# A change to a kernel

A Trainium2 kernel in raw Bass. Each change is traced through the code before it is run; then its result is given, and at the end why.

## The inputs

From the reference program:

~~~python
kernel_name = 'mk_metaformer_d4_conv_nchw256_r4_1cf09a'
~~~

The reference program's inputs, by name, type and shape:

~~~text
x: float32 [16, 64, 16, 16]
L0_conv_conv_up_w: float32 [32, 64, 3, 3]
L0_conv_conv_up_b: float32 [32]
L0_conv_centroids: float32 [32, 64]
L0_conv_upfc_w: float32 [64, 2048]
L0_conv_upfc_b: float32 [64]
L0_conv_t1_w: float32 [64, 128, 1, 1]
L0_conv_t1_b: float32 [64]
L0_conv_t2_w: float32 [64, 64, 1, 1]
L0_conv_t2_b: float32 [64]
L0_ffn_attention_mask: float32 [8, 1, 1, 1024]
L0_ffn_wr: float32 [64, 1]
L0_ffn_br: float32 [1]
L0_ffn_w1: float32 [64, 256]
L0_ffn_b1: float32 [256]
L0_ffn_w2: float32 [256, 64]
L0_ffn_b2: float32 [64]
L1_conv_w1: float32 [32, 64]
L1_conv_w2: float32 [64, 32]
L1_conv_w_enc: float32 [1, 64]
L1_conv_b_enc: float32 [1]
L1_ffn_gate_w: float32 [64, 16]
L1_ffn_gate_b: float32 [16]
L1_ffn_w1: float32 [16, 64, 128]
L1_ffn_w2: float32 [16, 64, 128]
L1_ffn_w3: float32 [16, 128, 64]
L2_conv_wq: float32 [128, 64]
L2_conv_wdw: float32 [64, 1, 3, 3]
L2_conv_wpw: float32 [256, 64]
L2_conv_wout: float32 [64, 128]
L2_conv_bout: float32 [64]
L2_ffn_Wr: float32 [64, 8]
L2_ffn_br: float32 [8]
L2_ffn_ln_g: float32 [8, 64]
L2_ffn_ln_b: float32 [8, 64]
L2_ffn_W1: float32 [8, 64, 256]
L2_ffn_b1: float32 [8, 256]
L2_ffn_W2: float32 [8, 256, 64]
L2_ffn_b2: float32 [8, 64]
L3_conv_w: float32 [64, 64, 3, 3]
L3_ffn_Wr: float32 [64, 8]
L3_ffn_br: float32 [8]
L3_ffn_W1: float32 [8, 64, 128]
L3_ffn_b1: float32 [8, 128]
L3_ffn_W2: float32 [8, 128, 64]
L3_ffn_b2: float32 [8, 64]
L3_ffn_gamma: float32 [64]
L3_ffn_beta: float32 [64]
~~~

## The kernel

This version passes the check below. Parts that the changes do not touch are left out, as marked.

~~~python
from contextlib import ExitStack, contextmanager
import concourse.bass as bass
from concourse import mybir
F32 = mybir.dt.float32
F32R = mybir.dt.float32r
I32 = mybir.dt.int32
ALU = mybir.AluOpType
ACT = mybir.ActivationFunctionType
X_AXIS = mybir.AxisListType.X
P = 128
B, C, H, W = 16, 64, 16, 16
PIX = H * W
TOK = B * PIX
NT = TOK // P
G = 4
TG = NT // G
BG = B // G
QG = BG // 2
CHUNK = 512
NCHUNK = TOK // CHUNK
# ... lines 21 to 24 left out
TOPK0 = PIX // 2 - 1
E1, H1 = 16, 128
E2, H2 = 8, 256
E3, H3 = 8, 128
HEADS, DH = 8, 16
INNER = HEADS * DH
def build(nc, a, out):
    ctx = ExitStack()
    with ctx:
        SIZE = dict(all=75 * 1024, early=79 * 1024, gated=52 * 1024)
        BASE = dict(all=(nc.sbuf_base + 31) // 32 * 32)
# ... lines 36 to 45 left out
        def sb(name, shape, dt=F32, region="all"):
            size = 4
            for d in shape[1:]:
                size *= d
            at = BASE[region] + used[region]
            used[region] += (size + 31) // 32 * 32
            assert used[region] <= SIZE[region], (name, region, used[region])
            place[name] = at
            return nc.alloc_sbuf_tensor_at(name, shape, dt, offset=at)
# ... lines 55 to 75 left out
        ps = ctx.enter_context(nc.psum_tensor("ps", [P, 8, 512], F32))
        ident = sb("ident", [P, P])
        ones = sb("ones", [P, P])
# ... lines 79 to 81 left out
        X = sb("X", [P, NT, C])
        XIN = sb("XIN", [P, B // 2, PIX])
        U = sb("U", [P, NT, C])
# ... lines 85 to 88 left out
        tokP = over("tokP", "tokT", [P, TOK // 2])
# ... lines 90 to 105 left out
        convT = [sb(f"convT{i}", [P, 2, PIX], region="early") for i in range(2)]
# ... lines 107 to 137 left out
        mlp_hid = [sb(f"mlp_hid{i}", [P, 2, PIX], region="early") for i in range(2)]
        mlp_out = [sb(f"mlp_out{i}", [P, 2, PIX], region="early") for i in range(2)]
# ... lines 140 to 146 left out
        wl = sb("wl", [B, PIX], region="early")
        wm = sb("wm", [P, NT])
        tk = sb("tk", [B, PIX + 1], region="early")
        m8 = sb("m8", [B, 8], region="early")
        ffn_hid = [sb(f"ffn_hid{i}", [P, 2, CHUNK], region="hg") for i in range(2)]
        ffn_hid += [sb(f"ffn_hid{i + 2}", [P, 2, CHUNK], region="early") for i in range(2)]
        ffn_outT = [sb(f"ffn_outT{i}", [P, CHUNK], region="early") for i in range(2)]
# ... lines 154 to 174 left out
        disp_rows = sb("disp_rows", [P, CHUNK], region="mid")
        disp_all = sb("disp_all", [P, 2, E1 // 4, CHUNK], region="mid")
        disp_dram = [nc.dram_tensor(f"disp_dram{ne}", [NCHUNK, ne, CHUNK], F32).ap() for ne in (E1, E2)]
        r8 = [sb(f"r8{i}", [P, NT], region="mid") for i in range(8)]
        act_buf = [sb(f"act_buf{i}", [P, CHUNK], region="mid") for i in range(2)]
        hid_buf = [sb(f"hid_buf{i}", [P, CHUNK], region="mid") for i in range(4)]
        hid_buf += [tok_split[i][:, :, :, :].rearrange("p t h c -> p (t h c)").bitcast(F32)[:, j * CHUNK:(j + 1) * CHUNK]
                for i in range(2) for j in range(2)]
        out_acc = sb("out_acc", [P, CHUNK], region="mid")
# ... lines 184 to 188 left out
        route1 = [route(XIN[:, :, :], HT, E1), route(U[:, :, :], HT, E1)]
        route2 = [route(U[:, :, :], NT, E2)]
# ... lines 191 to 199 left out
        dw_out = sb("dw_out", [P, G, CHUNK], region="mid")
        dw_diag = sb("dw_diag", [P, 9, P], region="mid")
        tap_prod = [sb(f"tap_prod{i}", [P, CHUNK], region="mid") for i in range(2)]
# ... lines 203 to 234 left out
        sc_hi = sb("sc_hi", [C, 1], F32R, region="mid")
        nsc = [sb(f"nsc{i}", [C, 1], region="mid") for i in range(2)]
        cw_t = sb("cw_t", [P, 9, C], region="last")
        conv_copy = [sb(f"conv_copy{i}", [P, 2, PIX], region="last") for i in range(2)]
        wr_8 = sb("wr_8", [P, E3], region="last")
        br_8 = sb("br_8", [B, E3], region="last")
        gam = sb("gam", [P, C], region="last")
        bet = sb("bet", [P, C], region="last")
        w1_8raw = sb("w1_8raw", [P, E3, H3], region="last")
        w2_8 = sb("w2_8", [P, E3, C], region="last")
        b1_8 = sb("b1_8", [E3, H3], region="last")
# ... lines 246 to 251 stand in the diff
        dia = sb("dia", [B, B, 2, 2], region="last")
        hotT = sb("hotT", [E3, 2, B], region="last")
        dwT = sb("dwT", [E3, B], region="last")
        pow8 = sb("pow8", [P, 8])
        placed = sb("placed", [P, 2 * B], region="last")
        packed_f = sb("packed_f", [P, 4], region="last")
        packed = sb("packed", [P, 4], I32, region="last")
        wsel = sb("wsel", [P, 2 * B], region="last")
        b1u = sb("b1u", [P, 2, B], region="last")
        b2u = sb("b2u", [P, B // 2], region="last")
        w1_pick = [sb(f"w1_pick{i}", [P, 2, H3], region="last") for i in range(2)]
        w2_pick = [sb(f"w2_pick{i}", [P, C], region="last") for i in range(8)]
        gelu_buf = [hid_buf[i // 2][:, (i % 2) * PIX:(i % 2 + 1) * PIX] for i in range(8)]
        sum_copy = [sb(f"sum_copy{i}", [P, PIX], region="last") for i in range(2)]
# ... lines 266 to 286 left out
        vlink, plink = vchain.link, pchain.link
# ... lines 288 to 318 left out
        def consts_pool(pool):
# ... lines 320 to 322 left out
            pool.memset(ones[:, :], 1.0).then_inc(s["consts"], 1)
            for n in range(8):
                pool.memset(pow8[:, n:n + 1], float(E3 ** n))
# ... lines 326 to 330 left out
        s_cu, s_t, s_fc = [[sem(f"w_{part}_{step}") for step in ("ps", "copied")] for part in ("cu", "t", "fc")]
        def keep_clock(pe, bank, count, tile=None):
            tile = ones if tile is None else tile
            for _ in range(count):
                pe.matmul(ps[:, bank, 0:P], tile[:, :], tile[:, :], start=True, stop=True)
        def xt_tensor(pe):
            pe.wait_ge(s["ident"], 1)
            keep_clock(pe, 2, 5, ident)
# ... lines 339 to 343 left out
        def xt_scalar(act):
            for g in range(G):
                act.wait_ge(s["xt_ps"], g + 1)
                act.activation(X[:, g * TG:(g + 1) * TG, :].rearrange("p t c -> p (t c)"), ps[:, 4 + g, :],
                               ACT.Copy).then_inc(s["xt_done"], 1)
        def w0_tensor(pe):
# ... lines 350 to 359 left out
            keep_clock(pe, 2, 11, ident)
# ... lines 361 to 366 left out
        def w0_scalar(act):
            act.wait_ge(s_cu[0], 1)
            src = ps[0:C, 0, 0:9 * K0].rearrange("p (t k) -> p t k", k=K0)
            for h in range(2):
                last = act.activation(w_cu_t[h * C:(h + 1) * C, :, :], src, ACT.Copy)
            last.then_inc(s_cu[1], 1)
            act.wait_ge(s_t[0], 1)
            for h in range(2):
                act.activation(t1a_t[h * C:(h + 1) * C, :], ps[0:C, 1, 0:C], ACT.Copy)
                act.activation(t1b[:, h, :], ps[0:C, 1, C:2 * C], ACT.Copy)
                act.activation(t2_t[h * C:(h + 1) * C, :], ps[0:C, 1, 2 * C:3 * C], ACT.Copy)
                last = act.activation(centT[h * C:(h + 1) * C, :], ps[0:C, 1, 3 * C:3 * C + K0], ACT.Copy)
            last.then_inc(s_t[1], 1)
        def fc_scalar(act):
            act.wait_ge(s_fc[0], 1)
            act.activation(fcT[:, :, :].rearrange("p j c -> p (j c)"), ps[:, 2:4, :].rearrange("p a b -> p (a b)"),
                           ACT.Copy).then_inc(s_fc[1], 1)
        def ln_stats(dve, g, src, ready):
# ... lines 385 to 390 left out
            dve.tensor_tensor(mean_diff[:, t0:t1_], st[:, :, 1], st[:, :, 4], ALU.subtract)
# ... lines 392 to 417 left out
        def ln_norm(act, g, rstd_sem, u_sem, src=X, dst=None, by_dve=TG // 2):
            act.wait_ge(*rstd_sem(g + 1))
            for t in range(by_dve, TG):
                tt = g * TG + t
                last = act.activation(U[:, tt, :] if dst is None else dst[:, t, :], src[:, tt, :], ACT.Identity,
                                      bias=nmr[:, tt:tt + 1], scale=rstd[:, tt:tt + 1])
# ... lines 424 to 426 left out
        def chunk_stats(dve, i, src, ready, step):
# ... lines 428 to 433 left out
            elif step == 4:
                dve.tensor_tensor(mean2x[:, sl], st[:, :, 1], st[:, :, 4], ALU.add)
                dve.tensor_tensor(mean_diff[:, sl], st[:, :, 1], st[:, :, 4], ALU.subtract)
# ... lines 437 to 447 left out
        def chunk_norm(act, i, rstd_sem, u_sem, src=X, dst=U):
            act.wait_ge(*rstd_sem(i + 1))
            for t in range(4):
                one = bass.ds(i * 4 + t, 1)
                last = act.activation(dst[:, one, :], src[:, one, :], ACT.Identity, bias=nmr[:, one], scale=rstd[:, one])
            last.then_inc(u_sem.sem, 1)
        def ln_norm_vector(dve, g, rstd_sem, u_sem, src=X, dst=None, by_dve=TG // 2):
            if by_dve:
                dve.wait_ge(*rstd_sem(g + 1))
            for t in range(by_dve):
                tt = g * TG + t
                last = dve.tensor_scalar(U[:, tt, :] if dst is None else dst[:, t, :], src[:, tt, :], rstd[:, tt:tt + 1],
# ... lines 460 to 465 left out
        def split(dve, us, u, ready):
            vlink(dve.tensor_copy(us[:, :, 0, :], u))
            dve.tensor_tensor(us[:, :, 1, :], u, us[:, :, 0, :].bitcast(F32), ALU.subtract).then_inc(ready.sem, 1)
# ... lines 469 to 479 left out
        def pair(tile, t):
            return tile[:, t:t + 2, :].rearrange("p t c -> p (t c)")
        def half(i):
            return slice(i * C, (i + 1) * C)
        def c0_pool(pool):
# ... lines 485 to 490 left out
            def feature(g):
                pool.wait_ge(*m["c0_xc"](g + 1))
                pool.tensor_tensor(U[:, g * TG:(g + 1) * TG, :], tok_tmp[g % 2][:, :, :], bc(pow_out[:, g, 0, :], C),
# ... lines 494 to 499 left out
        def c0_vector(dve):
# ... lines 501 to 504 left out
            def stats(g):
# ... lines 506 to 510 left out
                vlink(dve.reciprocal(n2[:, sl], pow_in[:, g, 0, :]))
                vlink(dve.scalar_tensor_tensor(n2b[:, sl], var[:, sl], float(C), n2[:, sl], ALU.mult, ALU.mult))
# ... lines 513 to 524 left out
            def soft(g):
# ... lines 526 to 528 left out
                vlink(dve.tensor_reduce(logit[:, :, :], bank, X_AXIS, ALU.add))
                vlink(dve.tensor_reduce(R8[0][:, :], logit[:, :, :], X_AXIS, ALU.max))
                dve.tensor_tensor(logit_sub[:, :, :], logit[:, :, :], bc(R8[0][:, :], K0), ALU.subtract).then_inc(m["c0_sub"].sem, 1)
                dve.wait_ge(*m["c0_le"](g + 1))
                vlink(dve.tensor_reduce(R8[1][:, :], logit_exp[:, :, :], X_AXIS, ALU.add))
                vlink(dve.reciprocal(R8[2][:, :], R8[1][:, :]))
# ... lines 535 to 545 left out
        def c0_scalar(act):
            act.wait_ge(s["consts"], NCONST)
            wwait(act, "b_cu")
            def padded(g):
# ... lines 550 to 553 left out
                act.activation(dst[:, :, 1:1 + H, 1:1 + W], ps[:, 1, :].rearrange("p (q y x) -> p q y x", q=2, x=W),
                               ACT.Copy).then_inc(m["c0_xp"].sem, 1)
            def conv_out(g):
# ... lines 557 to 559 left out
                for r in range(2):
                    last = act.activation(convT[g % 2][:, r, :], ps[:, 2 + r, 0:PIX], ACT.Identity, bias=b_cu[:, :])
                last.then_inc(m["c0_cv"].sem, 1)
            def expo(g):
# ... lines 564 to 566 left out
                act.activation(logit_exp[:, :, :], logit_sub[:, :, :], ACT.Exp).then_inc(m["c0_le"].sem, 1)
            def feature(g):
                act.wait_ge(*m["c0_ft_ps"](g + 1))
                act.activation(tokP[:, g * CHUNK:(g + 1) * CHUNK], ps[:, 0, :], ACT.Copy).then_inc(m["c0_ft"].sem, 1)
# ... lines 571 to 579 left out
        def c0_tensor(pe):
            def units(g):
# ... lines 582 to 587 left out
                for i in range(4):
                    last = pe.transpose(ps[:, 1, i * P:(i + 1) * P], pair(unit[g % 2], 2 * i), ident[:, :])
                last.then_inc(m["c0_xt_ps"].sem, 1)
            def conv(g):
                xp = padded_pair[g % 2][:, :, :].rearrange("p q (y x) -> p q y x", x=PADW)
                if g == 0:
                    keep_clock(pe, 2, 2, ident)
# ... lines 595 to 597 left out
                for step in range(5):
                    for part in range(2):
# ... lines 600 to 603 left out
                        for q in range(2):
                            for r in range(2):
                                cols = slice((2 * q + part) * K0, (2 * q + part + 1) * K0)
                                last = pe.matmul(ps[cols, 2 + r, 0:PIX], w_cu_t[half(r), t, :],
                                                 xp[half(r), q, dy:dy + H, dx:dx + W], start=(step == 0), stop=(t in (4, 8)))
                last.then_inc(m["c0_cv_ps"].sem, 1)
            def logits_t(g):
# ... lines 611 to 614 left out
                keep_clock(pe, 6, 2, ident)
# ... lines 616 to 621 left out
            def pool_up(g):
# ... lines 623 to 625 left out
                for q in range(2):
                    at = slice((2 * g + q) * C, (2 * g + q + 1) * C)
                    for h in range(2):
                        t = 4 * q + 2 * h
                        pe.matmul(ps[:, 7, at], pair(unit[g % 2], t), pair(assign[g % 2], t), start=(h == 0), stop=(h == 1))
# ... lines 631 to 651 left out
        def u_vector(dve):
# ... lines 653 to 656 left out
            dve.tensor_reduce(blockmask[:, :], ident[:, :].rearrange("p (j k) -> p j k", k=K0), X_AXIS, ALU.add).then_inc(m["u_block"].sem, 1)
# ... lines 658 to 669 left out
            dve.reciprocal(inv, r).then_inc(m["u_inv"].sem, 1)
# ... lines 671 to 814 left out
        def ln_vector(dve, rstd_sem, u_sem, fs_sem, ps_sem, extra=None, by_dve=TG // 2):
            for g in range(G):
# ... lines 817 to 820 left out
                split(dve, tok_split[g % 2], U[:, sl, :], fs_sem)
# ... lines 822 to 839 left out
        def ln_scalar(act, rstd_sem, u_sem, ps_sem, ft_sem, first_wait=(), sums=None, by_dve=TG // 2):
            ln_norm(act, 0, rstd_sem, u_sem, by_dve=by_dve)
            for g in range(G):
# ... lines 843 to 847 left out
                for j in (2 * g, 2 * g + 1):
                    act.wait_ge(*ps_sem(j + 1))
                    if sums is None:
                        act.activation(tokT[:, j * CHUNK:(j + 1) * CHUNK], ps[:, j % 2, :], ACT.Copy).then_inc(ft_sem.sem, 1)
# ... lines 852 to 857 left out
        def f_pool(pool):
# ... lines 859 to 861 left out
            for g in range(G):
                sl = slice(g * TG, (g + 1) * TG)
                pool.tensor_tensor(X[:, sl, :], X[:, sl, :], U[:, sl, :], ALU.add).then_inc(m["f_u"].sem, 1)
        YB = (6, 5, 6, 5)
        F_BY_DVE = (0, 0, TG // 2, TG // 2)
        def f_vector(dve):
# ... lines 868 to 883 left out
            dve.scalar_tensor_tensor(tk[:, 0:PIX], tk[:, 0:PIX], -2.9e38, wl[:, :], ALU.is_le, ALU.mult).then_inc(m["f_mask"].sem, 1)
# ... lines 885 to 908 left out
        def f_scalar(act):
            def pairs(g):
                act.wait_ge(*m["f_ft_ps"](g + 1))
                act.activation(tokP[:, g * CHUNK:(g + 1) * CHUNK], ps[:, g % 2, :], ACT.Copy).then_inc(m["f_ft"].sem, 1)
# ... lines 913 to 920 left out
            def gelu(u):
                for r in range(2):
# ... lines 923 to 925 left out
                    act.activation(ffn_hid[u % 4][:, r, :], ps[:, HID0[u % 2] + r, :], ACT.Gelu_apprx_tanh,
                                   bias=b_f1[:, u % 2:u % 2 + 1]).then_inc(m["f_h"].sem, 1)
            def move(g):
# ... lines 929 to 931 left out
                act.activation(ffn_outT[g % 2][:, :], ps[:, 4, :], ACT.Identity, bias=b_f2[:, :]).then_inc(m["f_y"].sem, 1)
# ... lines 933 to 942 left out
        def f_tensor(pe):
# ... lines 944 to 975 left out
            def hidden(u):
                g, hc = u // 2, u % 2
                for r in range(2):
                    if u >= 2:
                        pe.wait_ge(*m["f_h"](2 * (u - 2) + r + 1))
                    pe.matmul(ps[:, HID0[u % 2] + r, :], f1_raw[half(r), hc * P:(hc + 1) * P],
                              tokP[half(r), g * CHUNK:(g + 1) * CHUNK], start=True, stop=True).then_inc(m["f_h_ps"].sem, 1)
# ... lines 983 to 1028 left out
        def v_consts(dve):
# ... lines 1030 to 1033 left out
            scale = 0.5 / (PIX // 4)
# ... lines 1035 to 1037 left out
            dve.scalar_tensor_tensor(band[:, 3:4], band[:, 1:2], 1.0 / scale, band[:, 2:3], ALU.mult, ALU.mult).then_inc(m["v_band"].sem, 1)
            wwait(dve, "wenc")
            dve.wait_ge(s["consts"], NCONST)
            dve.tensor_scalar(wencb[:, :], ones[0:C, 0:C], wenc[:, :], None, ALU.mult).then_inc(m["v_band"].sem, 1)
        def v_vector(dve):
# ... lines 1043 to 1060 left out
            dve.tensor_reduce(bs[3][:, :], ba[2][:, :, :], X_AXIS, ALU.add).then_inc(m["v_y"].sem, 1)
# ... lines 1062 to 1077 left out
        def v_scalar(act):
# ... lines 1079 to 1082 left out
            act.activation(ba[0][:, :, :].rearrange("p b k -> p (b k)"), ps[0:C, 1, 0:C], ACT.Sigmoid,
                           bias=b_enc[:, :]).then_inc(m["v_a"].sem, 1)
# ... lines 1085 to 1123 left out
        def router_tensor(pe, g, w2, ne, bank, done):
            for t in range(g * TG, (g + 1) * TG):
                at = t * 2 * ne
# ... lines 1127 to 1135 left out
        def router_logits(dve, mm, rts, half, ne, bias, bank, rescale=None):
# ... lines 1137 to 1146 left out
            dve.tensor_tensor(rt[1], rt[0], bc(r[0], ne), ALU.subtract).then_inc(mm["sub"].sem, 1)
# ... lines 1148 to 1179 left out
        def router_scalar(act, mm, rts, half):
            act.wait_ge(*mm["sub"](half + 1))
            act.activation(rts[half][2], rts[half][1], ACT.Exp).then_inc(mm["exp"].sem, 1)
        def router_move(act, mm, half, bank):
            act.wait_ge(*mm["dt_ps"](half + 1))
            act.activation(disp_rows[:, half * 2 * P:(half + 1) * 2 * P], ps[:, bank, 0:2 * P], ACT.Copy).then_inc(mm["dt"].sem, 1)
        def router_store(sp, mm, ne, chunks, half, stored):
# ... lines 1187 to 1189 left out
            for j in chunks:
                at = j % per * rows
                sp.dma_start(dram[j].rearrange("e (t s) -> t e s", s=P),
                             disp_rows[at:at + rows, j // per * P:(j // per + 1) * P]).then_inc(stored, 16)
            sp.wait_ge(stored, 16 * (chunks[-1] + 1))
        def router_load(sp, mm, ne, i, landed):
            pairs = ne // 4
            dram = disp_dram[0 if ne == E1 else 1]
            for k in range(2):
# ... lines 1199 to 1201 left out
                if alone:
                    for r in range(2):
                        sp.dma_start(disp_all[r * C:(r + 1) * C, 0, 0:1, :],
                                     dram[0, r * 2 * pairs:r * 2 * pairs + 1, :].unsqueeze(0).to_broadcast([C, 1, CHUNK])).then_inc(landed[2], 16)
                for r in range(2):
                    src = dram[i, r * 2 * pairs + k * pairs + alone:r * 2 * pairs + (k + 1) * pairs, :]
                    sp.dma_start(disp_all[r * C:(r + 1) * C, k, alone:pairs, :],
                                 src.unsqueeze(0).to_broadcast([C, pairs - alone, CHUNK])).then_inc(landed[k], 16)
# ... lines 1210 to 1255 left out
        def e1_weights_vector(dve):
# ... lines 1257 to 1259 left out
            dve.tensor_tensor(gw2[:, 1, :], gw[:, :], gw2[:, 0, :].bitcast(F32), ALU.subtract).then_inc(s_gw, 1)
        def e1_weights_scalar(act, step):
# ... lines 1262 to 1264 left out
            act.activation(w12[:, 0, k, 4 * i:4 * i + 4, :], w12_raw[:, k, 4 * i:4 * i + 4, :], ACT.Copy).then_inc(s_w12h, 1)
        def e1_weights_pool(pool):
            for k in range(2):
                for i in range(4):
                    sl = slice(4 * i, 4 * i + 4)
                    pool.wait_ge(s_w12h, 4 * k + i + 1)
                    pool.tensor_tensor(w12[:, 1, k, sl, :], w12_raw[:, k, sl, :], w12[:, 0, k, sl, :].bitcast(F32),
                                       ALU.subtract).then_inc(s_w12, 1)
        def e1_pool(pool):
            ln_pool(pool, 1e-5, e1["var"], e1["rstd"])
            hmask_pool(pool)
            def between(i, p):
# ... lines 1277 to 1280 left out
                if i == 0 or (i == 1 and p == 1):
                    e = (PAIRS1 - 1) * i + p - 1
                    pool.wait_ge(*prep["hi"](e + 1))
                    pool.tensor_tensor(w1_6[:, 1, e, :], w1_whole[:, 1, e, :], w1_6[:, 0, e, :].bitcast(F32),
                                       ALU.subtract).then_inc(prep["lo"].sem, 1)
# ... lines 1286 to 1368 left out
        def prep_gates(dve):
            wwait(dve, "e2s")
            vlink(dve.tensor_copy(gw2_6[:, 0, :], gw_6[:, :]))
            dve.tensor_tensor(gw2_6[:, 1, :], gw_6[:, :], gw2_6[:, 0, :].bitcast(F32), ALU.subtract).then_inc(prep["gates"].sem, 1)
# ... lines 1373 to 1382 left out
        def prep_scalar(act, e):
# ... lines 1384 to 1389 left out
            else:
                act.activation(w1_6[:, 0, f, :], w1_raw[:, f, :], ACT.Copy, scale=lng[:, f:f + 1]).then_inc(prep["hi"].sem, 1)
# ... lines 1392 to 1454 left out
        def e1_scalar(act):
            mm = e1
            for g in range(G + 1):
                if g < G:
                    ln_norm(act, g, mm["rstd"], mm["xu"], by_dve=E1_BY_DVE[g])
                if g >= 1:
                    for j in (2 * g - 2, 2 * g - 1):
                        act.wait_ge(*mm["ft_ps"](j + 1))
                        act.activation(tokT[:, j * CHUNK:(j + 1) * CHUNK], ps[:, j % 2, :], ACT.Copy).then_inc(mm["ft"].sem, 1)
# ... lines 1464 to 1600 left out
        def q_center(dve, g):
# ... lines 1602 to 1606 left out
            dve.tensor_tensor(q_buf[g % 2][:, :, :].rearrange("p t (h d) -> p (t h) d", d=DH), src, bc(qr[0][:, :], DH),
                              ALU.subtract).then_inc(m["d_ql"].sem, 1)
# ... lines 1609 to 1655 left out
        def d_padded(act, g):
# ... lines 1657 to 1661 left out
            act.activation(dst[:, :, 1:1 + H, 1:1 + W], ps[:, TR_BANK[g], :].rearrange("p (q y x) -> p q y x", q=2, x=W),
                           ACT.Copy).then_inc(m["d_xp"].sem, 1)
        def d_scalar(act):
            def k_exp(g):
# ... lines 1666 to 1668 left out
                for r in range(2):
                    for q in range(QG):
                        b = BG * g + QG * r + q
                        last = act.activation(group_buf(g, r)[:, q * PIX:(q + 1) * PIX], ps[:, r, q * PIX:(q + 1) * PIX], ACT.Exp,
                                              bias=nkm[:, b:b + 1], accum_out=ksum[:, b:b + 1])
                last.then_inc(m["d_ke"].sem, 1)
            def v_move(g):
# ... lines 1676 to 1678 left out
                act.activation(v_tok[g % 2][:, :, :].rearrange("p t c -> p (t c)"), ps[:, 4:6, :].rearrange("p r c -> p (r c)"),
                               ACT.Copy).then_inc(m["d_v"].sem, 1)
            def k_move(g):
# ... lines 1682 to 1684 left out
                act.activation(k_tok[:, :, :].rearrange("p t c -> p (t c)"), ps[:, 0:2, :].rearrange("p r c -> p (r c)"),
                               ACT.Copy).then_inc(m["d_kt"].sem, 1)
            def q_exp(g):
                act.wait_ge(*m["d_ql"](g + 1))
                flat = q_buf[g % 2][:, :, :].rearrange("p t c -> p (t c)")
                act.activation(flat, flat, ACT.Exp).then_inc(m["d_qe"].sem, 1)
            def q_move(g, r):
                n = 2 * g + r
                act.wait_ge(*m["d_qt_ps"](n + 1))
                act.activation(q_T[:, n * CHUNK:(n + 1) * CHUNK], ps[:, 7, :], ACT.Copy).then_inc(m["d_qt"].sem, 1)
# ... lines 1695 to 1717 left out
            act.activation(dw_out[:, G - 1, :], ps[:, 6, :], ACT.Copy).then_inc(m["d_kl"].sem, 1)
# ... lines 1719 to 1743 left out
        def d_tensor(pe):
            def q_logits(g):
# ... lines 1746 to 1750 left out
                for i in range(4):
                    at = g * CHUNK + i * P
# ... lines 1753 to 1805 left out
            def att(g):
# ... lines 1807 to 1814 left out
                for n in range(BG):
                    r, q = n // QG, n % QG
                    at = (BG * g + n) * PIX
# ... lines 1818 to 1820 left out
            def proj(g):
# ... lines 1822 to 1826 left out
                for i in range(4):
                    for r in range(2):
                        at = (2 * i + r) * C
                        last = pe.matmul(ps[:, 4 + g % 2, at:at + C], group_buf(g, r)[:, i * P:(i + 1) * P], wo[:, :], start=True, stop=True)
# ... lines 1831 to 1840 left out
                    last.then_inc(m["d_cv_ps"].sem, 1)
# ... lines 1842 to 1858 left out
            keep_clock(pe, 6, 8)
# ... lines 1860 to 1886 left out
            keep_clock(pe, 3, 4)
# ... lines 1888 to 1958 left out
        def e2_vector(dve):
# ... lines 1960 to 1968 left out
            dve.tensor_tensor(b1_6[:, :], b1_t[:, :], ps[:, 6, 0:2 * E2], ALU.add).then_inc(prep["bias"].sem, 1)
# ... lines 1970 to 1977 left out
            def chunk(i, prev, taps=False):
                for p in range(PAIRS2):
# ... lines 1980 to 1984 left out
                    elif prev is not None:
# ... lines 1986 to 2002 left out
        def e2_scalar(act):
            mm = e2
            for g in range(G):
                for j in (2 * g, 2 * g + 1):
                    act.wait_ge(*mm["ft_ps"](j + 1))
                    act.activation(tokT[:, j * CHUNK:(j + 1) * CHUNK], ps[:, j % 2, :], ACT.Copy).then_inc(mm["ft"].sem, 1)
# ... lines 2009 to 2012 left out
            act.wait_ge(*prep["bias"](1))
            def chunk(i, prev):
                for u in range(U2):
# ... lines 2016 to 2018 left out
                    act.activation(hid_buf[u % 8][:, :], ps[:, u % 4, :], ACT.Gelu, bias=b1_6[:, unit:unit + 1]).then_inc(mm["act"].sem, 1)
# ... lines 2020 to 2026 left out
        def e2_tensor(pe):
# ... lines 2028 to 2030 left out
            def hidden(i, u):
                e, h = EXPERT2[u], u % 2
                pe.wait_ge(*mm["act"](i * U2 + (u + 1)))
                for part in range(2):
                    last = pe.matmul(ps[:, u % 4, :], w1_6[:, part, e, h * P:(h + 1) * P], tokT[:, bass.ts(i, CHUNK)],
# ... lines 2036 to 2049 left out
            def chunk(i, prev):
                for p in range(PAIRS2):
                    for u in range(4 * p, 4 * p + 4):
                        hidden(i, u)
                    if p == 0 and prev is None:
                        keep_clock(pe, 5, 12)
# ... lines 2056 to 2061 left out
                    elif prev is not None:
# ... lines 2063 to 2086 left out
        def q_scalar(act):
            def padded(g):
# ... lines 2089 to 2092 left out
                act.activation(dst[:, :, 1:1 + H, 1:1 + W], ps[:, g % 2, :].rearrange("p (q y x) -> p q y x", q=2, x=W),
                               ACT.Copy).then_inc(m["q_xp"].sem, 1)
            def move(g):
# ... lines 2096 to 2098 left out
                for r in range(2):
                    last = act.activation(conv_copy[g % 2][:, r, :], ps[:, 2 + 2 * (g % 2) + r, 0:PIX], ACT.Copy)
# ... lines 2101 to 2108 left out
        def q_tensor(pe):
            pe.wait_ge(*m["q_w"](1))
            def tr(g):
# ... lines 2112 to 2114 left out
                elif g == 0:
                    pe.wait_ge(*e2["act"](4 + NCHUNK * U2))
                for i in range(4):
                    t = g * TG + 2 * i
                    last = pe.transpose(ps[:, g % 2, i * P:(i + 1) * P], U[:, t:t + 2, :].rearrange("p t c -> p (t c)"), ident[:, :])
                last.then_inc(m["q_ft_ps"].sem, 1)
            def conv(g):
# ... lines 2122 to 2125 left out
                elif g == 1:
                    pe.wait_ge(*e2["w"](2 + NCHUNK * PAIRS2))
                for t in range(9):
                    dy, dx = t // 3, t % 3
                    for r in range(2):
                        for q in range(2):
                            rows, cols = slice(r * C, (r + 1) * C), slice(q * C, (q + 1) * C)
                            last = pe.matmul(ps[cols, 2 + 2 * (g % 2) + r, 0:PIX], cw_t[rows, t, :],
                                             xp[rows, q, dy:dy + H, dx:dx + W], start=(t == 0), stop=(t == 8))
                last.then_inc(m["q_cv_ps"].sem, 1)
            def back(g):
# ... lines 2137 to 2139 left out
                elif g == 1:
# ... lines 2141 to 2160 left out
        sig8 = signals((G, "i_var i_rstd i_fs i_u i_xb z_var z_rstd z_u x8 i_ft_ps i_ft"),
                       (1, "i_sum i_mean i_lg_ps i_l i_e i_rw i_ld_ps i_l2 i_e2 i_w i_we i_top i_tr_ps i_tr i_bc_ps i_ready"),
                       (4 + NU, "i_h"), (8 + NU, "i_y_ps"), (NU, "i_h_ps i_ws i_ws2"), (2 + NCHUNK, "i_yc i_t_ps i_z"))
        m.update(sig8)
        CAP = -(-TOK * 5 // 4 // E3)
        def i_sync(sp):
# ... lines 2167 to 2169 left out
            wdma(sp, "i8", br_8[:, :], a["L3_ffn_br"].unsqueeze(0).to_broadcast([B, E3]))
# ... lines 2171 to 2177 left out
        def i_pool(pool):
# ... lines 2179 to 2186 left out
            def picks(i):
                ids = pool.value_load(packed[0:1, i // 2:i // 2 + 1], min_val=0, max_val=E3 ** 8 - 1)
                for n in range(4 * (i % 2), 4 * (i % 2) + 4):
                    e = pool.snap((ids >> (3 * n)) & (E3 - 1), min_val=0, max_val=E3 - 1)
                    pool.wait_ge(*m["i_y_ps"](4 * i + 4))
                    u = 4 * i + n % 4
                    pool.tensor_tensor(w2_pick[n][:, :], w2_8[:, bass.ds(e, 1), :].rearrange("p e c -> p (e c)"),
                                       wsel[:, u:u + 1].to_broadcast([P, C]), ALU.mult).then_inc(m["i_ws2"].sem, 1)
            for i in range(NCHUNK):
                picks(i)
                if i in (4, 6):
                    ln_rstd(pool, (i - 4) // 2, 1e-5, m["z_var"], m["z_rstd"])
            for g in (2, 3):
# ... lines 2200 to 2208 stand in the diff
                if not I_BY_DVE[g]:
                    dve.sem_inc(m["i_fs"].sem, 1)
                    continue
                for t in range(I_BY_DVE[g]):
# ... lines 2213 to 2240 stand in the diff
            for k in range(2):
                prob = im[3] if k == 0 else im[6]
                vlink(dve.tensor_reduce(i1[2 + k][:, :], prob[:, :], X_AXIS, ALU.max))
                vlink(dve.tensor_scalar(im[4][:, :], prob[:, :], i1[2 + k][:, :], None, ALU.is_equal))
                vlink(dve.tensor_tensor(im[5][:, :], im[4][:, :], rv, ALU.mult))
                vlink(dve.tensor_reduce(i1[1][:, :], im[5][:, :], X_AXIS, ALU.max))
                dve.tensor_scalar(iw[:, k, 0:1], i1[1][:, :], -1.0, 16.0, ALU.mult, ALU.add)
                vlink(dve.tensor_scalar(hot[:, k, :], im[5][:, :], i1[1][:, :], None, ALU.is_equal))
                if k == 0:
                    vlink(dve.scalar_tensor_tensor(im[6][:, :], hot[:, 0, :], -2.0, im[3][:, :], ALU.mult, ALU.add))
            dve.tensor_tensor(i1[0][:, :], i1[3][:, :], i1[2][:, :], ALU.subtract).then_inc(m["i_w"].sem, 1)
            dve.wait_ge(*m["i_we"](1))
            vlink(dve.tensor_scalar(i1[3][:, :], i1[1][:, :], 1.0, None, ALU.add))
            vlink(dve.reciprocal(iw[:, 0, 1:2], i1[3][:, :]))
            vlink(dve.tensor_tensor(iw[:, 1, 1:2], i1[1][:, :], iw[:, 0, 1:2], ALU.mult))
            vlink(dve.tensor_scalar(im[0][:, :], hot[:, 0, :], iw[:, 0, 1:2], None, ALU.mult))
            dve.scalar_tensor_tensor(im[7][:, :], hot[:, 1, :], iw[:, 1, 1:2], im[0][:, :], ALU.mult, ALU.add)
# ... lines 2258 to 2260 left out
            tp = ps[0:E3, 2, :]
# ... lines 2262 to 2266 left out
            vlink(dve.tensor_reduce(packed_f[:, :], placed[:, :].rearrange("p (a n) -> p a n", n=8), X_AXIS, ALU.add))
# ... lines 2268 to 2274 left out
            def finish(i):
                dve.wait_ge(*m["i_t_ps"](i + 3))
                us_ = U[:, 4 * i:4 * i + 4, :]
                dve.tensor_tensor(us_, us_, ps[:, BACK[i % 2], 0:4 * C].rearrange("p (t c) -> p t c", c=C), ALU.add).then_inc(m["i_z"].sem, 1)
            def picks(i):
                ids = dve.value_load(packed[0:1, i // 2:i // 2 + 1], min_val=0, max_val=E3 ** 8 - 1)
                for k in range(2):
                    for r in range(2):
                        n = 4 * (i % 2) + 2 * r + k
                        e = dve.snap((ids >> (3 * n)) & (E3 - 1), min_val=0, max_val=E3 - 1)
# ... lines 2285 to 2288 left out
            def zstats(g):
                dve.wait_ge(*m["i_z"](2 + 2 * g + 2))
                ln_stats(dve, g, U[:, g * TG:(g + 1) * TG, :], m["z_var"])
            def zout(g):
                sl = slice(g * TG, (g + 1) * TG)
                xc = tok_tmp[g % 2][:, :, :]
                ln_norm_vector(dve, g, m["z_rstd"], m["z_u"], src=U, dst=tok_tmp[g % 2], by_dve=Z_BY_DVE[g])
                vlink(dve.tensor_tensor(xc, xc, bcm(gam[:, :], TG), ALU.mult))
                dve.wait_ge(*m["i_xb"](g + 1))
                dve.tensor_tensor(X[:, sl, :], X[:, sl, :], xc, ALU.add).then_inc(m["x8"].sem, 1)
            for i in range(3):
                picks(i)
            for i in range(NCHUNK):
                if i + 3 < NCHUNK:
                    picks(i + 3)
                finish(i)
                if i % 2 == 1:
                    zstats(i // 2)
            for g in range(G):
                zout(g)
# ... lines 2309 to 2324 stand in the diff
            act.sem_inc(m["i_yc"].sem, 2)
            act.sem_inc(m["i_h"].sem, 4)
            def gelu(i):
                for n in range(4):
                    k, b = n // 2, 2 * i + n % 2
                    act.wait_ge(*m["i_h_ps"](4 * i + n + 1))
                    act.wait_ge(*m["i_y_ps"](4 * i + 4))
                    act.activation(gelu_buf[4 * (i % 2) + n], ps[:, HB[n], 0:PIX], ACT.Gelu,
                                   bias=b1u[:, k, b:b + 1]).then_inc(m["i_h"].sem, 1)
            def move(i):
                act.wait_ge(*m["i_y_ps"](4 * i + 12))
                act.wait_ge(*m["i_t_ps"](i + 1))
                act.activation(sum_copy[i % 2][:, :], ps[:, SUM[i % 2], 0:PIX], ACT.Identity,
                               bias=b2u[:, i:i + 1]).then_inc(m["i_yc"].sem, 1)
            def znorm_half(g, half):
                if half == 0:
                    act.wait_ge(*m["z_rstd"](g + 1))
                for t in range(4 * half, 4 * half + 4):
                    tt = g * TG + t
                    last = act.activation(tok_tmp[g % 2][:, t, :], U[:, tt, :], ACT.Identity, bias=nmr[:, tt:tt + 1], scale=rstd[:, tt:tt + 1])
                if half == 1:
                    last.then_inc(m["z_u"].sem, 1)
            gelu(0)
            for i in range(1, NCHUNK + 1):
                if i < NCHUNK:
                    gelu(i)
                move(i - 1)
                if i >= 5:
                    znorm_half((i - 5) // 2, (i - 5) % 2)
            for g in (2, 3):
                act.wait_ge(*m["x8"](g - 1))
# ... lines 2356 to 2382 stand in the diff
            pe.transpose(ps[0:E3, 2, 2 * B:3 * B], im[7][:, :], ident[0:B, 0:B])
            pe.matmul(ps[:, 2, P:P + 4 * B], ones[0:B, :], dia[:, :, :, :].rearrange("p b k v -> p (b k v)"), start=True,
                      stop=True).then_inc(m["i_tr_ps"].sem, 1)
            pe.wait_ge(*m["i_tr"](1))
            pe.matmul(ps[:, 3, 0:2 * B], b1_8[:, :], hotT[:, :, :].rearrange("p k b -> p (k b)"), start=True, stop=True)
            dv = dwT[:, :].rearrange("p (q r) -> p r q", r=2)
            for r in range(2):
                last = pe.matmul(ps[r * C:(r + 1) * C, 3, 2 * B:2 * B + B // 2], b2_8[:, :], dv[:, r, :], start=True, stop=True)
            last.then_inc(m["i_bc_ps"].sem, 1)
            keep_clock(pe, 4, 4)
            pe.wait_ge(*m["i_ready"](1))
            pe.wait_ge(*m["i_ft"](G))
            pe.sem_inc(m["i_y_ps"].sem, 8)
            pe.sem_inc(m["i_t_ps"].sem, 2)
            def hidden(i):
                for n in range(4):
# ... lines 2399 to 2401 left out
                    pe.matmul(ps[:, HB[n], 0:PIX], w1_pick[i % 2][half(r), k, :], tokP[half(r), i * PIX:(i + 1) * PIX],
                              start=True, stop=True).then_inc(m["i_h_ps"].sem, 1)
            def outp(i):
# ... lines 2405 to 2407 left out
                for k in range(2):
                    for r in range(2):
                        first = 4 * (i % 2)
                        pe.matmul(ps[half(r), SUM[i % 2], 0:PIX], w2_pick[first + 2 * r + k][:, :], gelu_buf[first + 2 * k + r], start=(k == 0),
                                  stop=(k == 1)).then_inc(m["i_y_ps"].sem, 1)
            def back(i):
                pe.wait_ge(*m["i_yc"](i + 3))
                pe.wait_ge(*m["i_z"](i + 1))
                for h in range(2):
                    last = pe.transpose(ps[:, BACK[i % 2], h * P:(h + 1) * P], sum_copy[i % 2][:, h * P:(h + 1) * P], ident[:, :])
# ... lines 2418 to 2437 left out
        def o_scalar(act):
            for g in range(G):
                act.wait_ge(s_ot, g + 1)
                act.activation(OUTB[:, 2 * g:2 * g + 2, :].rearrange("p q s -> p (q s)"), ps[:, 2 + g % 2, :], ACT.Copy).then_inc(s_oc, 1)
# ... lines 2442 to 2532 left out
~~~

## The check

Each version is built for the chip and then run in the instruction-level simulator with its race detector on. The run must end, and the outputs must be finite and agree with the reference within bounds. A version can fail by a data race, a semaphore race, a deadlock, NaN or inf, wrong values, a read of memory that it has not written, or a refusal by the build. The simulator fills memory that was never written with NaN and refuses most reads of bytes that still belong to an earlier tile. The race detector takes semaphore waits and drains, with what follows from them, as order. Queue order serves between TensorE's matmuls and transposes, except in the row-tile case below; on another engine it does not order a compute instruction's write after an earlier compute instruction's read, whatever the distance. It also counts as data races, when nothing orders them, two engines on one PSUM bank and 32-partition quadrant, reads included; two matmuls from different row tiles of one tiling mode into one bank and quadrant; and two Pool instructions in which different Q7 cores both read or both write the same 16 partitions, the cores being counted from each operand's start partition. A wait on an engine's compute instruction covers its earlier compute instructions. Most reads of SBUF or PSUM bytes last written under another tensor's name are refused, padding included.

## Change 1, to the kernel above

~~~diff
--- before.py
+++ after.py
@@ -246,6 +246,8 @@
         b2_8 = sb("b2_8", [E3, C], region="last")
         mean8 = sb("mean8", [P, B], region="last")
         im = [sb(f"im{i}", [B, E3], region="last") for i in range(8)]
+        pair_sums = sb("pair_sums", [P, B // 2], region="last")
+        load_part = sb("load_part", [B, B], region="last")
         i1 = [sb(f"i1_{i}", [B, 1], region="last") for i in range(4)]
         hot = sb("hot", [B, 2, E3], region="last")
         iw = sb("iw", [B, 2, 2], region="last")
@@ -2200,9 +2202,10 @@
                 ln_rstd(pool, g, 1e-5, m["z_var"], m["z_rstd"])
         Z_BY_DVE = (0, 0, TG // 2, TG // 2)
         I_BY_DVE = (0, TG // 2, TG // 2, TG // 2)
-        HB, SUM, BACK = (2, 3, 4, 5), (6, 1), (7, 0)
+        HB, SUM, BACK, I_BANK = (2, 3, 4, 5), (6, 1), (7, 0), (0, 1, 5, 6)
         def i_vector(dve):
             wwait(dve, "i8")
+            dve.memset(load_part[:, :], float(PIX) / float(CAP))
             vlink(dve.memset(mean8[:, :], 0.0))
             for g in range(G):
                 dve.wait_ge(*m["i_rstd"](g + 1))
@@ -2213,28 +2216,24 @@
                     tt = g * TG + t
                     last = dve.tensor_scalar(U[:, tt, :], X[:, tt, :], rstd[:, tt:tt + 1], nmr[:, tt:tt + 1], ALU.mult, ALU.add)
                 last.then_inc(m["i_fs"].sem, 1)
-            dve.wait_ge(*m["i_sum"](1))
+            for g in range(G):
+                dve.wait_ge(*m["i_ft_ps"](g + 1))
+                last = dve.tensor_reduce(pair_sums[:, 2 * g:2 * g + 2], ps[:, I_BANK[g], :].rearrange("p (q s) -> p q s", q=2), X_AXIS, ALU.add)
+            vlink(last)
             for r in range(2):
-                last = dve.tensor_scalar(mean8[half(r), :].rearrange("p (q r) -> p r q", r=2)[:, r, :], ps[half(r), 3, C:C + B // 2],
+                last = dve.tensor_scalar(mean8[half(r), :].rearrange("p (q r) -> p r q", r=2)[:, r, :], pair_sums[half(r), :],
                                          1.0 / PIX, None, ALU.mult)
             last.then_inc(m["i_mean"].sem, 1)
             dve.wait_ge(*m["i_lg_ps"](1))
-            vlink(dve.tensor_tensor(im[0][:, :], ps[0:B, 3, 0:E3], br_8[:, :], ALU.add))
-            vlink(dve.tensor_reduce(i1[0][:, :], im[0][:, :], X_AXIS, ALU.max))
-            dve.tensor_scalar(im[1][:, :], im[0][:, :], i1[0][:, :], None, ALU.subtract).then_inc(m["i_l"].sem, 1)
+            vlink(dve.scalar_tensor_tensor(im[0][:, :], ps[0:B, 3, 0:E3], -1.0, br_8[:, :], ALU.mult, ALU.subtract))
+            dve.tensor_reduce(i1[0][:, :], im[0][:, :], X_AXIS, ALU.min).then_inc(m["i_l"].sem, 1)
             dve.wait_ge(*m["i_e"](1))
-            vlink(dve.tensor_reduce(i1[0][:, :], im[2][:, :], X_AXIS, ALU.add))
-            vlink(dve.reciprocal(i1[1][:, :], i1[0][:, :]))
+            vlink(dve.reciprocal(i1[1][:, :], i1[2][:, :]))
             dve.tensor_scalar(im[3][:, :], im[2][:, :], i1[1][:, :], None, ALU.mult).then_inc(m["i_rw"].sem, 1)
             dve.wait_ge(*m["i_ld_ps"](1))
-            vlink(dve.tensor_scalar(im[4][:, :], ps[0:B, 3, 0:E3], float(PIX), None, ALU.mult))
-            vlink(dve.reciprocal(im[5][:, :], im[4][:, :]))
-            vlink(dve.tensor_scalar(im[4][:, :], im[5][:, :], float(CAP), 1.0, ALU.mult, ALU.min))
-            vlink(dve.tensor_tensor(im[0][:, :], im[3][:, :], im[4][:, :], ALU.mult))
-            vlink(dve.tensor_reduce(i1[0][:, :], im[0][:, :], X_AXIS, ALU.max))
-            dve.tensor_scalar(im[1][:, :], im[0][:, :], i1[0][:, :], None, ALU.subtract).then_inc(m["i_l2"].sem, 1)
+            vlink(dve.reciprocal(im[5][:, :], ps[0:B, 3, 0:E3]))
+            dve.scalar_tensor_tensor(im[1][:, :], im[5][:, :], 1.0, im[3][:, :], ALU.min, ALU.mult).then_inc(m["i_l2"].sem, 1)
             dve.wait_ge(*m["i_e2"](1))
-            vlink(dve.tensor_reduce(i1[0][:, :], im[2][:, :], X_AXIS, ALU.add))
             vlink(dve.reciprocal(i1[1][:, :], i1[0][:, :]))
             vlink(dve.tensor_scalar(im[3][:, :], im[2][:, :], i1[1][:, :], None, ALU.mult))
             rv = rev[0:B, 0:E3]
@@ -2309,16 +2308,16 @@
         def i_scalar(act):
             def pairs(g):
                 act.wait_ge(*m["i_ft_ps"](g + 1))
-                act.activation(tokP[:, g * CHUNK:(g + 1) * CHUNK], ps[:, g % 2, :], ACT.Copy).then_inc(m["i_ft"].sem, 1)
+                act.activation(tokP[:, g * CHUNK:(g + 1) * CHUNK], ps[:, I_BANK[g], :], ACT.Copy).then_inc(m["i_ft"].sem, 1)
             ln_norm(act, 0, m["i_rstd"], m["i_u"], by_dve=I_BY_DVE[0])
             for g in range(G):
                 if g + 1 < G:
                     ln_norm(act, g + 1, m["i_rstd"], m["i_u"], by_dve=I_BY_DVE[g + 1])
                 pairs(g)
             act.wait_ge(*m["i_l"](1))
-            act.activation(im[2][:, :], im[1][:, :], ACT.Exp).then_inc(m["i_e"].sem, 1)
+            act.activation(im[2][:, :], im[0][:, :], ACT.Exp, bias=i1[0][:, :], scale=-1.0, accum_out=i1[2][:, :]).then_inc(m["i_e"].sem, 1)
             act.wait_ge(*m["i_l2"](1))
-            act.activation(im[2][:, :], im[1][:, :], ACT.Exp).then_inc(m["i_e2"].sem, 1)
+            act.activation(im[2][:, :], im[1][:, :], ACT.Exp, accum_out=i1[0][:, :]).then_inc(m["i_e2"].sem, 1)
             act.wait_ge(*m["i_w"](1))
             act.activation(i1[1][:, :], i1[0][:, :], ACT.Exp).then_inc(m["i_we"].sem, 1)
             act.wait_ge(*m["i_ready"](1))
@@ -2356,27 +2355,22 @@
                 ln_norm(act, g, m["z_rstd"], m["z_u"], src=U, dst=tok_tmp[g % 2], by_dve=Z_BY_DVE[g])
         def i_tensor(pe):
             for g in range(G):
-                keep_clock(pe, 4, 12 if g == 0 else 2)
+                keep_clock(pe, 4, 12 if g == 0 else 8 if g == 1 else 4)
                 pe.wait_ge(*m["i_u"](g + 1))
                 if I_BY_DVE[g]:
                     pe.wait_ge(*m["i_fs"](g + 1))
-                if g >= 2:
-                    pe.wait_ge(*m["i_ft"](g - 1))
-                elif g == 0:
+                if g == 0:
                     pe.wait_ge(*m["q_xp"](G))
                 for i in range(4):
-                    last = pe.transpose(ps[:, g % 2, i * P:(i + 1) * P], pair(U, g * TG + 2 * i), ident[:, :])
+                    last = pe.transpose(ps[:, I_BANK[g], i * P:(i + 1) * P], pair(U, g * TG + 2 * i), ident[:, :])
                 last.then_inc(m["i_ft_ps"].sem, 1)
-                for i in range(4):
-                    at = C + 2 * g + i // 2
-                    last = pe.matmul(ps[:, 3, at:at + 1], pair(U, g * TG + 2 * i), ones[:, 0:1], start=(i % 2 == 0), stop=(i % 2 == 1))
-            last.then_inc(m["i_sum"].sem, 1)
+            keep_clock(pe, 4, 8)
             pe.wait_ge(*m["i_mean"](1))
             wwait(pe, "i8")
             pe.matmul(ps[0:B, 3, 0:E3], mean8[:, :], wr_8[:, :], start=True, stop=True).then_inc(m["i_lg_ps"].sem, 1)
             pe.wait_ge(*m["i_rw"](1))
-            pe.matmul(ps[0:B, 3, 0:E3], ones[0:B, 0:B], im[3][:, :], start=True, stop=True).then_inc(m["i_ld_ps"].sem, 1)
-            keep_clock(pe, 4, 10)
+            pe.matmul(ps[0:B, 3, 0:E3], load_part[:, :], im[3][:, :], start=True, stop=True).then_inc(m["i_ld_ps"].sem, 1)
+            keep_clock(pe, 4, 30)
             pe.wait_ge(*m["i_top"](1))
             for k in range(2):
                 pe.transpose(ps[0:E3, 2, k * B:(k + 1) * B], hot[:, k, :], ident[0:B, 0:B])
~~~

### Trace

1. The hunks, in order.
- Hunk 1: adds SBUF tensors `pair_sums` [128, 8] and `load_part` [16, 16] in region "last".
- Hunk 2: adds `I_BANK = (0, 1, 5, 6)` and a VectorE memset of `load_part` to PIX/CAP.
- Hunk 3: VectorE drops the `i_sum` wait, waits on `i_ft_ps` and reduces `ps[:, I_BANK[g], :]` into `pair_sums`; `mean8` reads `pair_sums`; both softmaxes are rewritten (`im[0]`, `im[1]`, `im[5]`, `i1[0]`, `i1[2]`, bank 3).
- Hunk 4: ScalarE `pairs(g)` reads bank `I_BANK[g]`; the first Exp activation gains `bias`, `scale`, `accum_out`, the second gains `accum_out`.
- Hunk 5: TensorE transposes go to `I_BANK[g]`; the `i_ft` wait for g >= 2, the bank 3 sum matmuls and the `i_sum` increment go; the load matmul uses `load_part`; `keep_clock` counts on bank 4 change.

2. Space. `pair_sums` takes 8 × 4 = 32 bytes a partition and `load_part` 16 × 4 = 64 bytes, 96 bytes in all. The size of region "last" is in lines left out, so no total is formed.

3. Who reads the transposed banks, and what orders the readers?
TensorE: `last.then_inc(m["i_ft_ps"].sem, 1)` after four transposes, so the count reaches 1, 2, 3, 4 for banks 0, 1, 5, 6.
ScalarE: `act.wait_ge(*m["i_ft_ps"](g + 1))`, then `act.activation(tokP[...], ps[:, I_BANK[g], :], ACT.Copy).then_inc(m["i_ft"].sem, 1)`.
VectorE: `dve.wait_ge(*m["i_ft_ps"](g + 1))`, then `dve.tensor_reduce(pair_sums[:, 2 * g:2 * g + 2], ps[:, I_BANK[g], :]...)`.
Each reader is ordered after the TensorE write. Both read all 128 partitions and all 512 columns of the same bank, so all four quadrants are shared. The question is whether either reader waits on the other, directly or through a chain.

4. Trip g = 0, bank 0. ScalarE program order: `ln_norm(0)`, `ln_norm(1)`, `pairs(0)`, `ln_norm(2)`, `pairs(1)`, `ln_norm(3)`, `pairs(2)`, `pairs(3)`.
VectorE enters its reduce loop after the `i_rstd` loop, then waits for `i_ft_ps` >= 1. That count comes from TensorE group 0, which waited on `i_u` >= 1 and `q_xp`. `i_u` >= 1 covers `ln_norm(0)` only, which precedes `pairs(0)`. The `i_rstd` waits come from Pool, and no printed Pool line waits on `i_ft`; Pool lines 2179 to 2186 are left out. In the other direction, `pairs(0)` waits on `i_ft_ps` >= 1 and on `i_rstd` through `ln_norm`, and neither follows the reduce, whose first signal is `vlink(last)` after the loop. On the printed lines the reduce of bank 0 and the copy of bank 0 have no order.

5. Middle trips.
g = 1, bank 1: VectorE waits `i_ft_ps` >= 2; TensorE group 1 waited `i_u` >= 2, which covers `ln_norm(1)`, still ahead of `pairs(0)` and `pairs(1)`. No order.
g = 2, bank 5: `i_ft_ps` >= 3 follows `i_u` >= 3, which covers `ln_norm(2)` and thus `pairs(0)`, but not `pairs(2)`. The removed `pe.wait_ge(*m["i_ft"](g - 1))` would have covered `pairs(0)` only. Bank 5 is read by both engines unordered.

6. Last trip, g = 3, bank 6. VectorE waits `i_ft_ps` >= 4, which follows `i_u` >= 4, covering at most `ln_norm(3)` and `pairs(1)`. `pairs(3)` is released by that same count of 4. `pairs(3)` cannot precede the count, and the reduce is issued straight after the wait, so no unseen line can place the copy before the reduce. For the reverse, ScalarE has only the `i_ft_ps` wait between `pairs(2)` and `pairs(3)`; its first wait on VectorE work after the reduce is `act.wait_ge(*m["i_l"](1))`, which comes after all four copies. The pair is unordered on every schedule. The Trainium skill, page "PSUM — Partial Sum Buffer", states that two different engines on one bank and quadrant at once collide, a ScalarE read against a VectorE read included, and that the guard goes by bank and quadrant, not by address. The check counts this as a data race.

7. The waits that go with the removed blocks. The `i_ft` wait protected reuse of banks 0 and 1 by groups 2 and 3; each group now has its own bank, so that reuse no longer exists. `i_sum` loses its increment and its printed wait together. Banks 5 and 6 are newly written here: bank 5 holds `ps[cols, 2 + 2 * (g % 2) + r, ...]` of the conv for odd g with r = 1, read by `move(g)` on ScalarE. The position of the last `move` against `i_u` >= 3 and the users of bank 6 in `back` are in lines left out. Later writes to HB and SUM banks follow `pe.wait_ge(*m["i_ft"](G))` and `i_mean`, which cover both readers.

8. `load_part`. The memset carries no semaphore, but the next VectorE instruction is linked, and TensorE reads it after `i_mean` and `i_rw`, both raised by later VectorE instructions; a wait covers the earlier ones. It is written whole under its own name before the read. As lhsT it is [16, 16] against `im[3]` [16, 8], giving `ps[0:B, 3, 0:E3]`, which fits.

9. `pair_sums`. Trips write columns 0:2, 2:4, 4:6, 6:8 from a [128, 2, 256] view. A bank holds four 128-column transposes of tile pairs; the old code summed i = 0, 1 into column 2g and i = 2, 3 into 2g + 1, which matches q = 0, 1. `vlink(last)` stands between the writes and the `mean8` read, whose input and output start on the same partition.

10. Softmax values. `im[0]` = −ps − br = −logit; `i1[0]` = min = −max; Exp with scale −1 gives exp(logit − max), and its sum lands in `i1[2]`. CAP = ceil(5120 / 8) = 640, so `load_part` = 0.4, and min(1 / (0.4 × sum), 1) equals min(CAP / (PIX × sum), 1). The second Exp has inputs in [0, 1] and needs no max. Ordering: `i1[0]` is read as bias, then rewritten by the second activation after `i_l2`, which follows `i_e`. `im[2]` is read by VectorE at `i_rw` and rewritten after `i_l2`. `i1[1]` is read at `i_rw` and rewritten after `i_e2`, which follows `i_l2`. `i_ld_ps` follows `i_rw`, ordering the bank 3 rewrite after the logit read. These accesses are ordered.

11. Weighing. No wait lacks its increment on the printed lines, and the arithmetic matches the old form. The certain fault is the pair of unordered PSUM reads by ScalarE and VectorE: first on bank 0 at g = 0 by the printed lines, and beyond doubt on bank 6 at g = 3. A possible hazard on banks 5 and 6 from the earlier phase ranks below it and is of the same kind. The run is expected to be stopped by a data race, a PSUM bank conflict.

Verdict before the run: it fails with a data race (chance of passing: 3 in 100).

### Result

The version failed with a data race.

~~~text
PsumBankConflict: PSUM bank conflict (core 0): DVE READ(ps) and the earlier Activation READ(ps) both use PSUM bank 0, partitions 0-31, and nothing orders them: the earlier instruction is Activation instruction #619 and engine DVE is only synchronized with Activation instructions through #614.
Prior Instruction I-2821 : ACT Activation wait:S[d_cv_ps]>=2 out=[dt.float32@tokP_62_set:[[2048, 128], [1, 512]]] in=[dt.float32@ps_set:[[4096, 128], [1, 512]], 0, 1, 0] func=ActivationFunctionType.Copy  update:S[d_kl]++1
Current Instruction I-4914 : DVE TensorReduce wait:S[d_cv_ps]>=2 out=[dt.float32@pair_sums_266_set:[[8, 128], [1, 2]]] in=[dt.float32@ps_set:[[4096, 128], [256, 2], [1, 256]]] op=AluOpType.add axis=AxisListType.X 
~~~

## Trying a fix

Step 4 found this: bank 0 is `I_BANK[0]`, Activation #619 is `pairs(0)`, and DVE I-4914 is the reduce. #614 ends `ln_norm(0)`; four normalisations and the copy follow. Each reduce needs its own copy finished, so waiting for `i_ft` cures all four banks without reversing the ScalarE order.

~~~diff
--- before.py
+++ after.py
@@ -2218,5 +2218,5 @@
                 last.then_inc(m["i_fs"].sem, 1)
             for g in range(G):
-                dve.wait_ge(*m["i_ft_ps"](g + 1))
+                dve.wait_ge(*m["i_ft"](g + 1))
                 last = dve.tensor_reduce(pair_sums[:, 2 * g:2 * g + 2], ps[:, I_BANK[g], :].rearrange("p (q s) -> p q s", q=2), X_AXIS, ALU.add)
             vlink(last)
~~~

`pairs(g)` waits for the transposes and raises `i_ft` once, so count g + 1 orders both before the reduce. No cycle appears: the copies need `i_rstd` and transposes, whose `i_fs` increments VectorE issued earlier. Later bank writes by TensorE follow `i_mean`. The space total is unchanged and the build got past it. Earlier users of banks 5 and 6, and the bytes under `load_part`, rest on left-out lines, but `i_u` likely covers the former. Passing is likely. Chance of passing: 88 in 100.

The patched version passed the check.

The run confirms that waiting for `i_ft` orders all four reduces after their copies, with no deadlock and no second fault; the patched version was not run on a chip. The patch cures the fault. It gives up the overlap of each reduce with its own copy, and `i_mean` now also waits for the last copy. "Each reduce needs its own copy finished" is too strict: an order either way would do. The copy could wait on the reduce, or the reduce could read the copied values in `tokP` after `i_ft`.

## Why change 1 failed

Two different engines on one PSUM bank and quadrant need an order between them, read against read included; the rule is in the check's text and in the Trainium skill, page "PSUM — Partial Sum Buffer". Before the change VectorE took its sums from bank 3, after `i_sum`, so it did not share the copied banks.

That page says overlapping readers raise status 1004 and mostly get wrong data, so a chip would be harmed where the two reads overlap (not run).

The trace in hindsight. Steps 3 and 4 decided it, naming the reported pair on bank 0 at g = 0.

Step 3 says "the count reaches 1, 2, 3, 4 for banks 0, 1, 5, 6"; the message prints a wait value of 2 for bank 0, likely a shared semaphore with a base set in left-out lines. The ordering argument is unaffected.

Steps 4 to 6 rested on the left-out `i_u` increment, step 4 also on left-out Pool lines; the message confirms no order at g = 0. The bank 6 conflict of step 6 was not reached. The patched version keeps `I_BANK` and passed, so the checker found no fault from step 7's possible hazard on banks 5 and 6, and the space that step 2 left untotalled sufficed.

To carry over. When a change makes a second engine access a PSUM bank and quadrant that another engine uses, reads included, check that waits order one access after the other, directly or through a chain; a shared wait on the TensorE producer orders neither reader against the other.
